# Shorter per-user gather list, with the overflow rows of each tile packed into one extra gather and routed by matmul through a shared PSUM bank

A Trainium2 kernel in raw Bass, reviewed for correctness before it was run.

## The reference

~~~python
import numpy as np
import jax
import jax.numpy as jnp
def _softmax(x, axis=-1):
    return jax.nn.softmax(x, axis=axis)
def _gelu(x):
    return jax.nn.gelu(x, approximate=True)
def _silu(x):
    return jax.nn.silu(x)
def _sigmoid(x):
    return jax.nn.sigmoid(x)
def _layernorm(x, axis=-1, eps=1e-05):
    m = jnp.mean(x, axis=axis, keepdims=True)
    v = jnp.var(x, axis=axis, keepdims=True)
    return (x - m) / jnp.sqrt(v + eps)
def _scatter_add(tgt, idx, src, axis=0):
    return tgt.at[idx].add(src)
def _segment_sum(src, seg, n):
    return jax.ops.segment_sum(src, seg, n)
kernel_name = 'mk_rec_standalone_d1_rec_r8_a6f00c'
def setup_inputs(seed: int=0):
    np.random.seed(seed)
    _w = jnp.asarray
    def _rec_inputs():
        import jax
        import jax.numpy as jnp
        _rk = jax.random.key(seed)
        r_sequence_ids = jax.random.randint(jax.random.fold_in(_rk, 1), (1024, 200), 35, 109962, jnp.int32)
        return r_sequence_ids
    r_sequence_ids = _rec_inputs()
    def _L0_rec_setup():
        import jax, jax.numpy as jnp
        import numpy as np
        N_ITEMS = 12500
        HIDDEN = 512
        BATCH = 64
        SEQ = 200
        key = jax.random.key(seed)
        k1, k2, k3 = jax.random.split(key, 3)
        sequence_ids = jax.random.randint(k1, (BATCH, SEQ), 0, 13750, dtype=jnp.int64 if jax.config.jax_enable_x64 else jnp.int32)
        emb_table = jax.random.normal(k2, (N_ITEMS, HIDDEN), dtype=jnp.float32) * 0.02
        proj_w = jax.random.normal(k3, (HIDDEN, N_ITEMS), dtype=jnp.float32) * 0.02
        proj_b = jnp.zeros((N_ITEMS,), dtype=jnp.float32)
        return {'sequence_ids': sequence_ids, 'emb_table': emb_table, 'proj_w': proj_w, 'proj_b': proj_b}
    _L0_rec_all = _L0_rec_setup()
    _L0_rec_in = {k: v for k, v in _L0_rec_all.items() if k in ('emb_table', 'proj_w', 'proj_b')}
    del _L0_rec_all
    return {'r_sequence_ids': r_sequence_ids, 'L0_rec_emb_table': _L0_rec_in['emb_table'], 'L0_rec_proj_w': _L0_rec_in['proj_w'], 'L0_rec_proj_b': _L0_rec_in['proj_b']}
def reference(r_sequence_ids, L0_rec_emb_table, L0_rec_proj_w, L0_rec_proj_b):
    import jax
    import jax.numpy as jnp
    def _L0_rec_ref(sequence_ids, emb_table, proj_w, proj_b):
        import jax, jax.numpy as jnp
        import numpy as np
        N_ITEMS = 12500
        HIDDEN = 512
        BATCH = 64
        SEQ = 200
        valid = sequence_ids < emb_table.shape[0]
        safe_ids = jnp.where(valid, sequence_ids, 0)
        seq_emb = emb_table[safe_ids]
        seq_emb = seq_emb * valid[..., None].astype(seq_emb.dtype)
        denom = jnp.maximum(valid.sum(axis=1, keepdims=True).astype(seq_emb.dtype), 1.0)
        user_repr = seq_emb.sum(axis=1) / denom
        logits = user_repr @ proj_w + proj_b
        return logits
    y = _L0_rec_ref(r_sequence_ids, L0_rec_emb_table, L0_rec_proj_w, L0_rec_proj_b)
    return y
_drawn_inputs = setup_inputs
def setup_inputs(seed=0):
    import zlib
    import numpy as np
    out = dict(_drawn_inputs(seed))
    spreads = {'L0_rec_proj_b': (0.0, 0.1)}
    factors = {'L0_rec_emb_table': 2.918, 'L0_rec_proj_w': 2.914}
    for name, (base, spread) in spreads.items():
        noise = np.random.default_rng([zlib.crc32(name.encode()), seed]).standard_normal(out[name].shape)
        drawn = base * np.exp(spread * noise) if base else spread * noise
        out[name] = jnp.asarray(drawn.astype(out[name].dtype))
    for name, factor in factors.items():
        out[name] = (out[name] * factor).astype(out[name].dtype)
    return out
~~~

## The kernel before

This version passed the check below.

~~~python
import concourse.bass as bass
from concourse import mybir
from contextlib import ExitStack
def mean_embedding_projection(nc, ids, table, proj, bias, out, FAST=36,
                              JOIN=(0, 12, 19, 24, 28, 31, 34, 37)):
    F32, F32R = mybir.dt.float32, mybir.dt.float32r
    I32, U32 = mybir.dt.int32, mybir.dt.uint32
    ALU, ACT, AX = mybir.AluOpType, mybir.ActivationFunctionType, mybir.AxisListType
    P = 128
    USERS, SEQ = ids.shape
    ITEMS, HID = table.shape
    TILES = USERS // P
    K = HID // P
    TOP = 8
    BW = 500
    NB = ITEMS // BW
    BACK = 2
    TURNS = TOP // BACK
    LISTED = -(-FAST // TOP) * TOP
    ROUNDS = LISTED // TOP
    RAW, SPLIT, BIAS, ROWS, LISTS, BANKS = 2, 5, 6, 12, 2, 6
    CH = 3
    COLS = FAST * TILES
    GROUP, STAGE = 2, 6
    AGAIN = LISTED - FAST
    MORE = -(-(SEQ - FAST) // TOP)
    KEY_OPS = 4
    SORT_OPS = KEY_OPS + 2 * ROUNDS
    SORT_FIRST, SORT_NEXT = (12, 15, 18, 21, 24), (3, 6, 9, 12, 15)
    SPLIT_FIRST = (2, 5, 8, 11, 14)
    TURN_AHEAD, MEAN_AHEAD, SUM_AHEAD = 2, 5, 6
    assert NB * BW == ITEMS and FAST % ROWS == 0 and ROWS % CH == 0 and STAGE * GROUP * BW >= TILES * SEQ
    assert len(SORT_FIRST) == len(SORT_NEXT) == ROUNDS and len(SPLIT_FIRST) == SPLIT
    start = [max(0, q - (SPLIT - 1)) if t else 0 for t, q in enumerate(JOIN)]
    LOADS = start[-1] + NB
    steps = []
    for q in range(LOADS):
        for t in range(1, TILES):
            if JOIN[t] == q:
                steps += [(x, t, 1) for x in range(start[t], q)]
        here = [t for t in range(TILES) if JOIN[t] <= q < start[t] + NB]
        steps.append((q, here[0], len(here)))
    units = [(q, first + m) for q, first, n in steps for m in range(n)]
    UNITS = len(units)
    assert UNITS == TILES * NB
    first_unit = [min(r for r, (x, _) in enumerate(units) if x == q) for q in range(LOADS)]
    last_unit = [max(r for r, (x, _) in enumerate(units) if x == q) for q in range(LOADS)]
    joined = [min(r for r, (_, x) in enumerate(units) if x == t) for t in range(TILES)]
    stores, at = [], 0
    for q, first, n in steps:
        for m in range(0, n, GROUP):
            stores.append((at + m, q, first + m, min(GROUP, n - m)))
        at += n
    def column_due(c):
        t, j = divmod(c, FAST)
        begin, end = max(0, joined[t - 1] - MEAN_AHEAD + 1), joined[t] - SUM_AHEAD
        return begin + (end - begin) * j // (FAST - 1)
    split_due = [None] * SPLIT + [min(last_unit[q - SPLIT] + 1, first_unit[q] - 1) for q in range(SPLIT, LOADS)]
    w_view = proj.rearrange("(k p) n -> p k n", p=P)
    out_view = out.rearrange("(m p) n -> p m n", p=P)
    ids_view = ids.rearrange("(m p) s -> p m s", p=P)
    bias_view = bias.rearrange("(b n) -> b n", n=BW)
    ctx = ExitStack()
    with ctx:
        def sb(name, shape, dt):
            return ctx.enter_context(nc.sbuf_tensor(name, shape, dt))
        def sem(name):
            return ctx.enter_context(nc.semaphore(name))
        ids_sb = sb("ids_sb", [P, TILES, SEQ], I32)
        shift = sb("shift", [P, SEQ], F32)
        key = sb("key", [P, SEQ], F32)
        top = sb("top", [P, LISTED], F32)
        index = sb("index", [P, LISTS, LISTED], U32)
        count = sb("count", [P, TILES], F32)
        count1 = sb("count1", [P, TILES], F32)
        inv_count = sb("inv_count", [P, TILES], F32)
        limit = sb("limit", [P, MORE], I32)
        over = sb("over", [P, TILES, MORE], F32)
        ones = sb("ones", [P, 1], F32)
        zero = sb("zero", [P, 1], F32)
        hit = sb("hit", [1, TILES, MORE], F32)
        rounds_f = sb("rounds_f", [1, 2 * TILES], F32)
        need = sb("need", [1, 2 * TILES], I32)
        rows = sb("rows", [P, ROWS, HID], F32)
        mean = sb("mean", [P, HID], F32)
        ident = sb("ident", [P, P], F32)
        mean_hi = sb("mean_hi", [P, TILES, K * P], F32R)
        mean_lo = sb("mean_lo", [P, TILES, K * P], F32R)
        fb_key = sb("fb_key", [P, SEQ + AGAIN], F32)
        fb_top = sb("fb_top", [P, TOP], F32)
        fb_index = sb("fb_index", [P, TOP], U32)
        fb_rows = sb("fb_rows", [P, BACK, HID], F32)
        w_raw = sb("w_raw", [P, RAW, K, BW], F32)
        w_hi = sb("w_hi", [P, SPLIT, K, BW], F32R)
        w_lo = sb("w_lo", [P, SPLIT, K, BW], F32R)
        bias_sb = sb("bias_sb", [P, BIAS, BW], F32)
        stage = sb("stage", [P, STAGE, GROUP, BW], F32)
        valid = stage[:].rearrange("p g m n -> p (g m n)")[:, 0:TILES * SEQ].rearrange("p (t s) -> p t s", t=TILES)
        acc = ctx.enter_context(nc.psum_tensor("acc", [P, BANKS, 512], F32))
        turned = ctx.enter_context(nc.psum_tensor("turned", [P, K * P], F32))
        sums = ctx.enter_context(nc.psum_tensor("sums", [P, HID], F32))
        overs = turned[0:1]
        s_ids0 = sem("first_ids_loaded")
        s_ids = sem("ids_loaded")
        s_const = sem("constants_set")
        s_ident = sem("identity_built")
        s_sort = sem("sort_steps")
        s_index = sem("index_ready")
        s_count = sem("count_steps")
        s_overs = sem("overs_summed")
        s_need = sem("needs_ready")
        s_zeroed = sem("groups_zeroed")
        s_rows = [sem(f"rows_gathered{i}") for i in range(ROWS)]
        s_summed = sem("columns_summed")
        s_mean = sem("means_ready")
        s_turned = sem("means_turned")
        s_mean_hi = sem("mean_hi_ready")
        s_mean_lo = sem("mean_lo_ready")
        s_fb = [sem(f"branch_steps{t}") for t in range(TILES)]
        s_fb_go = sem("branch_index_ready")
        s_fb_rows = sem("branch_rows_gathered")
        s_pool_passed = sem("pool_passed")
        s_dve_passed = sem("dve_passed")
        s_raw = [sem(f"w_loaded{i}") for i in range(RAW)]
        s_bias = [sem(f"bias_loaded{i}") for i in range(BIAS)]
        s_w_hi = sem("w_hi_ready")
        s_w_lo = sem("w_lo_ready")
        s_product = sem("products_done")
        s_moved = sem("banks_freed")
        s_stored = [sem(f"stored{i}") for i in range(STAGE)]
        block = ctx.enter_context(nc.Block())
        def further(engine, t):
            return (engine.value_load(need[0:1, t + TILES:t + TILES + 1], min_val=0, max_val=MORE),
                    engine.value_load(need[0:1, t:t + 1], min_val=0, max_val=MORE * TILES))
        @block.sync
        def _(sp):
            def load_w(q):
                if q >= RAW:
                    sp.wait_ge(s_w_lo, q - RAW + 1)
                sp.dma_start(w_raw[:, q % RAW], w_view[:, :, bass.ts(q % NB, BW)]).then_inc(s_raw[q % RAW], 16)
            def load_bias(q):
                if q >= BIAS:
                    sp.wait_ge(s_moved, last_unit[q - BIAS] + 1)
                sp.dma_start(bias_sb[:, q % BIAS],
                             bias_view[q % NB:q % NB + 1].to_broadcast([P, BW])).then_inc(s_bias[q % BIAS], 16)
            def store(g):
                r, q, first, n = stores[g]
                sp.wait_ge(s_moved, r + n)
                sp.dma_start(out_view[:, first:first + n, bass.ts(q % NB, BW)],
                             stage[:, g % STAGE, 0:n]).then_inc(s_stored[g % STAGE], 16)
            sp.dma_start(ids_sb[:, 0], ids_view[:, 0]).then_inc(s_ids0, 16)
            sp.dma_start(ids_sb[:, 1:], ids_view[:, 1:]).then_inc(s_ids, 16)
            for q in range(RAW):
                load_w(q)
            for q in range(BIAS):
                load_bias(q)
            for q in range(RAW, SPLIT + RAW):
                load_w(q)
            for r in range(UNITS):
                for g in range(len(stores)):
                    if stores[g][0] + stores[g][3] - 1 == r:
                        store(g)
                for q in range(SPLIT + RAW, LOADS):
                    if split_due[q - RAW] == r:
                        load_w(q)
                for q in range(BIAS, LOADS):
                    if last_unit[q - BIAS] == r:
                        load_bias(q)
            for i in range(STAGE):
                sp.wait_ge(s_stored[i], 16 * len(range(i, len(stores), STAGE)))
        @block.gpsimd
        def _(pool):
            def alone():
                pool.sem_inc(s_pool_passed, 1)
            pool.memset(ident[:], 0.0).then_inc(s_ident, 1)
            pool.wait_ge(s_ident, 1)
            pool.affine_select(out=ident[:], in_=ident[:], compare_op=ALU.not_equal, fill=1.0, base=0,
                               pattern=[[-1, P]], channel_multiplier=1).then_inc(s_ident, 1)
            pool.iota(limit[:], pattern=[[TOP, MORE]], base=FAST, channel_multiplier=0).then_inc(s_ident, 1)
            def gather(dst, column):
                return pool.indirect_dma_start(
                    out=dst, out_offset=None, in_=table,
                    in_offset=bass.IndirectOffsetOnAxis(ap=column, axis=0),
                    bounds_check=ITEMS - 1, oob_is_err=False)
            for t in range(TILES):
                for j in range(FAST):
                    c = FAST * t + j
                    if j % TOP == 0:
                        pool.wait_ge(s_index, ROUNDS * t + j // TOP + 1)
                    if c % CH == 0:
                        pool.wait_ge(s_zeroed, c // CH + 1)
                        alone()
                    elif j % TOP == 0:
                        alone()
                    gather(rows[:, c % ROWS], index[:, t % LISTS, j:j + 1]).then_inc(s_rows[c % ROWS], 16)
                pool.wait_ge(s_need, 1)
                rounds, rounds_before = further(pool, t)
                with pool.If(rounds > 0):
                    with pool.Fori(0, rounds) as r:
                        for turn in range(TURNS):
                            pool.wait_ge(s_fb_go, TURNS * (rounds_before + r) + (turn + 1))
                            alone()
                            for c in range(BACK):
                                gather(fb_rows[:, c], fb_index[:, BACK * turn + c:BACK * turn + c + 1]).then_inc(
                                    s_fb_rows, 16)
        @block.scalar
        def _(act):
            def clear(g):
                c = CH * g
                if c >= ROWS:
                    act.wait_ge(s_summed, c - ROWS + CH)
                nc.scalar.activation(rows[:, c % ROWS:c % ROWS + CH].rearrange("p c d -> p (c d)"),
                                     zero[:, 0:1].to_broadcast([P, CH * HID]), ACT.Copy).then_inc(s_zeroed, 1)
            def w_high(q):
                if q >= SPLIT:
                    act.wait_ge(s_product, last_unit[q - SPLIT] + 1)
                act.wait_ge(s_raw[q % RAW], 16 * (q // RAW + 1))
                nc.scalar.activation(w_hi[:, q % SPLIT], w_raw[:, q % RAW], ACT.Copy).then_inc(s_w_hi, 1)
            def mean_high(t):
                act.wait_ge(s_turned, t + 1)
                nc.scalar.activation(mean_hi[:, t], turned[:], ACT.Copy).then_inc(s_mean_hi, 1)
            act.wait_ge(s_const, 1)
            ring = ROWS // CH
            for g in range(ring):
                clear(g)
            w_high(0)
            w_high(1)
            for g in range(FAST // CH):
                clear(g + ring)
                if 2 + g < SPLIT:
                    w_high(2 + g)
            mean_high(0)
            for r in range(UNITS):
                for q in range(SPLIT, LOADS):
                    if split_due[q] == r + 1:
                        w_high(q)
                for g in range(FAST // CH, COLS // CH - ring):
                    if column_due(CH * g + CH - 1) == r:
                        clear(g + ring)
                if r + TURN_AHEAD + 1 in joined[1:]:
                    mean_high(joined.index(r + TURN_AHEAD + 1))
        @block.vector
        def _(dve):
            def alone():
                dve.sem_inc(s_dve_passed, 1)
            def keys(dst, t, step, at):
                dve.tensor_scalar(shift[:], ids_sb[:, t], 0.0, float(ITEMS), ALU.is_lt, ALU.mult).then_inc(step, 1)
                dve.wait_ge(step, at + 1)
                dve.tensor_tensor(dst, shift[:], ids_sb[:, t], ALU.add).then_inc(step, 1)
                dve.wait_ge(step, at + 2)
                dve.tensor_scalar(dst, dst, 0.0, -1.0, ALU.max, ALU.mult).then_inc(step, 1)
                dve.wait_ge(step, at + 3)
                dve.tensor_scalar(dst, dst, float(ITEMS), 0.0, ALU.add, ALU.max).then_inc(step, 1)
                dve.wait_ge(step, at + 4)
            def sort(t, r):
                at = SORT_OPS * t
                if r == 0:
                    keys(key[:], t, s_sort, at)
                eight = top[:, TOP * r:TOP * (r + 1)]
                dve.max(eight, key[:]).then_inc(s_sort, 1)
                dve.wait_ge(s_sort, at + KEY_OPS + 2 * r + 1)
                dve.tensor_scalar(index[:, t % LISTS, TOP * r:TOP * (r + 1)], eight, -1.0, float(ITEMS),
                                  ALU.mult, ALU.add).then_inc(s_index, 1)
                dve.match_replace(key[:], eight, key[:], -1.0).then_inc(s_sort, 1)
                dve.wait_ge(s_sort, at + KEY_OPS + 2 * r + 2)
            def add_further(t):
                rounds, rounds_before = further(dve, t)
                with dve.If(rounds > 0):
                    keys(fb_key[:, 0:SEQ], t, s_fb[t], 0)
                    at = KEY_OPS
                    for r in range(ROUNDS):
                        dve.max(fb_top[:], fb_key[:, 0:SEQ]).then_inc(s_fb[t], 1)
                        dve.wait_ge(s_fb[t], at + 2 * r + 1)
                        dve.match_replace(fb_key[:, 0:SEQ], fb_top[:], fb_key[:, 0:SEQ], -1.0).then_inc(s_fb[t], 1)
                        dve.wait_ge(s_fb[t], at + 2 * r + 2)
                    at += 2 * ROUNDS + 1
                    dve.tensor_copy(fb_key[:, SEQ:], fb_top[:, TOP - AGAIN:]).then_inc(s_fb[t], 1)
                    dve.wait_ge(s_fb[t], at)
                    per_round = 2 * TURNS + 2
                    with dve.Fori(0, rounds) as r:
                        step = per_round * r + at
                        dve.max(fb_top[:], fb_key[:]).then_inc(s_fb[t], 1)
                        dve.wait_ge(s_fb[t], step + 1)
                        alone()
                        dve.match_replace(fb_key[:], fb_top[:], fb_key[:], -1.0).then_inc(s_fb[t], 1)
                        dve.tensor_scalar(fb_index[:], fb_top[:], -1.0, float(ITEMS), ALU.mult, ALU.add)
                        for turn in range(TURNS):
                            dve.memset(fb_rows[:], 0.0).then_inc(s_fb_go, 1)
                            done = TURNS * (rounds_before + r) + (turn + 1)
                            dve.wait_ge(s_fb_rows, 16 * BACK * done)
                            for c in range(BACK):
                                dve.tensor_tensor(sums[:], sums[:], fb_rows[:, c], ALU.add).then_inc(s_fb[t], 1)
                                dve.wait_ge(s_fb[t], step + (2 + BACK * turn + c + 1))
                            alone()
            def add_column(c):
                t, j = divmod(c, FAST)
                dve.wait_ge(s_rows[c % ROWS], 16 * (c // ROWS + 1))
                if j == 0:
                    if t:
                        dve.wait_ge(s_mean, t)
                    dve.tensor_copy(sums[:], rows[:, c % ROWS]).then_inc(s_summed, 1)
                else:
                    dve.wait_ge(s_summed, c)
                    dve.tensor_tensor(sums[:], sums[:], rows[:, c % ROWS], ALU.add).then_inc(s_summed, 1)
            def mean_of(t):
                dve.wait_ge(s_summed, FAST * (t + 1))
                add_further(t)
                if t:
                    dve.wait_ge(s_turned, t)
                dve.tensor_scalar(mean[:], sums[:], inv_count[:, t:t + 1], None, ALU.mult).then_inc(s_mean, 1)
            def mean_low(t):
                dve.wait_ge(s_mean_hi, t + 1)
                dve.tensor_tensor(mean_lo[:, t], turned[:], mean_hi[:, t].bitcast(F32), ALU.subtract).then_inc(
                    s_mean_lo, 1)
            def w_low(q):
                dve.wait_ge(s_w_hi, q + 1)
                dve.tensor_tensor(w_lo[:, q % SPLIT], w_raw[:, q % RAW], w_hi[:, q % SPLIT].bitcast(F32),
                                  ALU.subtract).then_inc(s_w_lo, 1)
            def move_out(r):
                q, _ = units[r]
                g = max(x for x in range(len(stores)) if stores[x][0] <= r)
                if r == first_unit[q]:
                    dve.wait_ge(s_bias[q % BIAS], 16 * (q // BIAS + 1))
                if r == stores[g][0] and g >= STAGE:
                    dve.wait_ge(s_stored[g % STAGE], 16 * (g // STAGE))
                dve.wait_ge(s_product, r + 1)
                dve.tensor_tensor(stage[:, g % STAGE, r - stores[g][0]], acc[:, r % BANKS, 0:BW],
                                  bias_sb[:, q % BIAS], ALU.add).then_inc(s_moved, 1)
            dve.memset(zero[:], 0.0).then_inc(s_const, 1)
            dve.memset(ones[:], 1.0).then_inc(s_const, 1)
            dve.wait_ge(s_ids0, 16)
            for r in range(ROUNDS):
                sort(0, r)
            dve.wait_ge(s_ids, 16)
            dve.tensor_scalar(valid, ids_sb[:], float(ITEMS), None, ALU.is_lt).then_inc(s_count, 1)
            dve.wait_ge(s_count, 1)
            dve.tensor_reduce(count[:], valid, AX.X, ALU.add).then_inc(s_count, 1)
            dve.wait_ge(s_count, 2)
            dve.wait_ge(s_ident, 3)
            dve.tensor_tensor(over[:], count[:].rearrange("p (t o) -> p t o", o=1).to_broadcast([P, TILES, MORE]),
                              limit[:].rearrange("p (o r) -> p o r", o=1).to_broadcast([P, TILES, MORE]),
                              ALU.is_gt).then_inc(s_count, 1)
            dve.tensor_scalar(count1[:], count[:], 1.0, None, ALU.max).then_inc(s_count, 1)
            dve.wait_ge(s_count, 4)
            dve.reciprocal(inv_count[:], count1[:]).then_inc(s_count, 1)
            for c in range(FAST):
                add_column(c)
                if c == 3:
                    dve.wait_ge(s_count, 5)
                    dve.wait_ge(s_overs, 1)
                    dve.tensor_scalar(hit[:].rearrange("o t r -> o (t r)"), overs[0:1, 0:TILES * MORE], 1.0, None,
                                      ALU.min).then_inc(s_count, 1)
                    dve.wait_ge(s_count, 6)
                    dve.memset(rounds_f[:, 0:1], 0.0)
                    for t in range(1, TILES):
                        dve.tensor_reduce(rounds_f[:, t:t + 1], hit[:, 0:t].rearrange("o t r -> o (t r)"), AX.X, ALU.add)
                    dve.tensor_reduce(rounds_f[:, TILES:], hit[:], AX.X, ALU.add).then_inc(s_count, 1)
                    dve.wait_ge(s_count, 7)
                    dve.tensor_copy(need[:], rounds_f[:]).then_inc(s_need, 1)
                    dve.wait_ge(s_need, 1)
                if c in SPLIT_FIRST:
                    w_low(SPLIT_FIRST.index(c))
                if c in SORT_FIRST:
                    sort(1, SORT_FIRST.index(c))
            mean_of(0)
            mean_low(0)
            for r in range(UNITS):
                move_out(r)
                for q in range(SPLIT, LOADS):
                    if split_due[q] == r:
                        w_low(q)
                for c in range(FAST, COLS):
                    if column_due(c) == r:
                        add_column(c)
                        t, j = divmod(c, FAST)
                        if j in SORT_NEXT and t + 1 < TILES:
                            sort(t + 1, SORT_NEXT.index(j))
                if r + MEAN_AHEAD in joined[1:]:
                    mean_of(joined.index(r + MEAN_AHEAD))
                if r + TURN_AHEAD + 1 in joined[1:]:
                    mean_low(joined.index(r + TURN_AHEAD + 1))
        @block.tensor
        def _(pe):
            def turn(t):
                pe.wait_ge(s_mean, t + 1)
                if t:
                    pe.wait_ge(s_mean_lo, t)
                for k in range(K):
                    last = nc.tensor.transpose(turned[:, k * P:(k + 1) * P], mean[:, k * P:(k + 1) * P], ident[:])
                last.then_inc(s_turned, 1)
            pe.wait_ge(s_count, 3)
            pe.wait_ge(s_const, 2)
            nc.tensor.matmul(overs[0:1, 0:TILES * MORE], ones[:], over[:].rearrange("p t r -> p (t r)"),
                             start=True, stop=True).then_inc(s_overs, 1)
            pe.wait_ge(s_ident, 2)
            pe.wait_ge(s_need, 1)
            turn(0)
            for r in range(UNITS):
                q, t = units[r]
                if r + TURN_AHEAD in joined[1:]:
                    turn(joined.index(r + TURN_AHEAD))
                if r == joined[t]:
                    pe.wait_ge(s_mean_lo, t + 1)
                if r == first_unit[q]:
                    pe.wait_ge(s_w_lo, q + 1)
                if r >= BANKS:
                    pe.wait_ge(s_moved, r - BANKS + 1)
                bank = acc[:, r % BANKS, 0:BW]
                for k in range(K):
                    hi, lo = (x[:, t, k * P:(k + 1) * P] for x in (mean_hi, mean_lo))
                    high, low = (x[:, q % SPLIT, k] for x in (w_hi, w_lo))
                    nc.tensor.matmul(bank, hi, high, start=k == 0, stop=False)
                    nc.tensor.matmul(bank, hi, low, start=False, stop=False)
                    last = nc.tensor.matmul(bank, lo, high, start=False, stop=k == K - 1)
                last.then_inc(s_product, 1)
_INS = ["r_sequence_ids", "L0_rec_emb_table", "L0_rec_proj_w", "L0_rec_proj_b"]
def kernel(**inputs):
    import numpy as _np
    import concourse.bacc as _bacc
    from concourse import mybir as _mybir
    from concourse.bass_utils import run_bass_kernel_spmd as _run
    nc = _bacc.Bacc("TRN2", target_bir_lowering=False, num_devices=1)
    arrays, args = {}, []
    for name in _INS:
        a = _np.ascontiguousarray(inputs[name])
        arrays[f"in_{name}_dram"] = a
        args.append(nc.dram_tensor(f"in_{name}_dram", a.shape, _mybir.dt.from_np(a.dtype), kind="ExternalInput").ap())
    shape = (arrays["in_r_sequence_ids_dram"].shape[0], arrays["in_L0_rec_proj_w_dram"].shape[1])
    args.append(nc.dram_tensor("out_0_dram", shape, _mybir.dt.float32, kind="ExternalOutput").ap())
    mean_embedding_projection(nc, *args)
    r = _run(nc, [arrays], core_ids=[0])
    return r.results[0]["out_0_dram"]
~~~

## The change

The change cuts the gathered columns per 128-user tile from 36 to 26. The ids that users hold beyond 26 are packed into at most 128 shared slots, fetched with one extra gather, and added back to their users through a 0/1 selection matmul. Slot positions come from a bf16 prefix-sum matmul over the excess counts. A tile falls back to the existing branch when a user has more than 40 ids or the slots do not suffice. With fewer columns to gather, tiles join the projection earlier, and the bias ring shrinks to make room for the new buffers.

~~~diff
--- before.py
+++ after.py
@@ -1,10 +1,10 @@
 import concourse.bass as bass
 from concourse import mybir
 from contextlib import ExitStack
-def mean_embedding_projection(nc, ids, table, proj, bias, out, FAST=36,
-                              JOIN=(0, 12, 19, 24, 28, 31, 34, 37)):
-    F32, F32R = mybir.dt.float32, mybir.dt.float32r
+def mean_embedding_projection(nc, ids, table, proj, bias, out, FAST=26,
+                              JOIN=(0, 11, 16, 20, 23, 25, 27, 29)):
+    F32, F32R, BF16 = mybir.dt.float32, mybir.dt.float32r, mybir.dt.bfloat16
     I32, U32 = mybir.dt.int32, mybir.dt.uint32
     ALU, ACT, AX = mybir.AluOpType, mybir.ActivationFunctionType, mybir.AxisListType
     P = 128
     USERS, SEQ = ids.shape
@@ -15,23 +15,27 @@
     BW = 500
     NB = ITEMS // BW
     BACK = 2
     TURNS = TOP // BACK
+    ROUNDS = 5
+    SORTED = ROUNDS * TOP
+    REST = SORTED - FAST
+    REST_AT = 18
     LISTED = -(-FAST // TOP) * TOP
-    ROUNDS = LISTED // TOP
-    RAW, SPLIT, BIAS, ROWS, LISTS, BANKS = 2, 5, 6, 12, 2, 6
-    CH = 3
+    RAW, SPLIT, BIAS, ROWS, LISTS, BANKS = 2, 5, 4, 12, 2, 6
+    CH = 2
     COLS = FAST * TILES
     GROUP, STAGE = 2, 6
     AGAIN = LISTED - FAST
     MORE = -(-(SEQ - FAST) // TOP)
     KEY_OPS = 4
     SORT_OPS = KEY_OPS + 2 * ROUNDS
-    SORT_FIRST, SORT_NEXT = (12, 15, 18, 21, 24), (3, 6, 9, 12, 15)
-    SPLIT_FIRST = (2, 5, 8, 11, 14)
-    TURN_AHEAD, MEAN_AHEAD, SUM_AHEAD = 2, 5, 6
-    assert NB * BW == ITEMS and FAST % ROWS == 0 and ROWS % CH == 0 and STAGE * GROUP * BW >= TILES * SEQ
-    assert len(SORT_FIRST) == len(SORT_NEXT) == ROUNDS and len(SPLIT_FIRST) == SPLIT
+    SORT_NEXT, SELECT_NEXT, LIST_NEXT, SLOTS_NEXT = (1, 3, 5, 7, 9), 11, 16, 21
+    SPLIT_FIRST = (0, 2, 4, 7, 10)
+    TURN_AHEAD, MEAN_AHEAD, REST_AHEAD, SUM_AHEAD = 2, 4, 5, 6
+    VALUES, PLACE, TOTALS, BEFORE = P, P + REST, 2 * P, 2 * P + 2 * TILES
+    assert NB * BW == ITEMS and FAST % CH == 0 and ROWS % CH == 0 and STAGE * GROUP * BW >= TILES * SEQ
+    assert len(SORT_NEXT) == ROUNDS and len(SPLIT_FIRST) == SPLIT and PLACE < TOTALS
     start = [max(0, q - (SPLIT - 1)) if t else 0 for t, q in enumerate(JOIN)]
     LOADS = start[-1] + NB
     steps = []
     for q in range(LOADS):
@@ -68,10 +72,10 @@
             return ctx.enter_context(nc.semaphore(name))
         ids_sb = sb("ids_sb", [P, TILES, SEQ], I32)
         shift = sb("shift", [P, SEQ], F32)
         key = sb("key", [P, SEQ], F32)
-        top = sb("top", [P, LISTED], F32)
-        index = sb("index", [P, LISTS, LISTED], U32)
+        top = sb("top", [P, SORTED], F32)
+        index = sb("index", [P, LISTS, SORTED], U32)
         count = sb("count", [P, TILES], F32)
         count1 = sb("count1", [P, TILES], F32)
         inv_count = sb("inv_count", [P, TILES], F32)
         limit = sb("limit", [P, MORE], I32)
@@ -80,8 +84,29 @@
         zero = sb("zero", [P, 1], F32)
         hit = sb("hit", [1, TILES, MORE], F32)
         rounds_f = sb("rounds_f", [1, 2 * TILES], F32)
         need = sb("need", [1, 2 * TILES], I32)
+        many = sb("many", [P, 2 * TILES], BF16)
+        fits = sb("fits", [P, TILES], F32)
+        misses = sb("misses", [P, TILES], F32)
+        rest = sb("rest", [P, TILES], BF16)
+        before = sb("before", [P, TILES], F32)
+        through = sb("through", [P, TILES], F32)
+        ones_b = sb("ones_b", [P, P], BF16)
+        earlier = sb("earlier", [P, P], BF16)
+        slot_row = sb("slot_row", [P, P], I32)
+        slot_col = sb("slot_col", [P, 1], I32)
+        slots = sb("slots", [P, P], F32)
+        own_slot = sb("own_slot", [P, 1], F32)
+        below = sb("below", [P, P], F32)
+        select = sb("select", [P, P], F32)
+        placed = sb("placed", [P, LISTS, P], F32)
+        rank = sb("rank", [P, 1], F32)
+        chosen = sb("chosen", [P, REST], F32)
+        value = sb("value", [P, 1], F32)
+        rest_index = sb("rest_index", [P, LISTS], U32)
+        rest_rows = sb("rest_rows", [P, HID], F32)
+        rest_mean = sb("rest_mean", [P, HID], F32)
         rows = sb("rows", [P, ROWS, HID], F32)
         mean = sb("mean", [P, HID], F32)
         ident = sb("ident", [P, P], F32)
         mean_hi = sb("mean_hi", [P, TILES, K * P], F32R)
@@ -98,15 +123,26 @@
         valid = stage[:].rearrange("p g m n -> p (g m n)")[:, 0:TILES * SEQ].rearrange("p (t s) -> p t s", t=TILES)
         acc = ctx.enter_context(nc.psum_tensor("acc", [P, BANKS, 512], F32))
         turned = ctx.enter_context(nc.psum_tensor("turned", [P, K * P], F32))
         sums = ctx.enter_context(nc.psum_tensor("sums", [P, HID], F32))
-        overs = turned[0:1]
+        overs = sums[0:1]
         s_ids0 = sem("first_ids_loaded")
         s_ids = sem("ids_loaded")
         s_const = sem("constants_set")
         s_ident = sem("identity_built")
         s_sort = sem("sort_steps")
         s_index = sem("index_ready")
+        s_totals = sem("totals_summed")
+        s_before = sem("places_summed")
+        s_select = sem("select_steps")
+        s_listed = sem("rests_listed")
+        s_placed = sem("places_ready")
+        s_slot = sem("slot_steps")
+        s_rest_index = sem("rest_index_ready")
+        s_rest_zeroed = sem("rest_rows_zeroed")
+        s_rest_rows = sem("rest_rows_gathered")
+        s_rest = sem("rests_summed")
+        s_rest_mean = sem("rest_means_ready")
         s_count = sem("count_steps")
         s_overs = sem("overs_summed")
         s_need = sem("needs_ready")
         s_zeroed = sem("groups_zeroed")
@@ -176,16 +212,27 @@
             pool.wait_ge(s_ident, 1)
             pool.affine_select(out=ident[:], in_=ident[:], compare_op=ALU.not_equal, fill=1.0, base=0,
                                pattern=[[-1, P]], channel_multiplier=1).then_inc(s_ident, 1)
             pool.iota(limit[:], pattern=[[TOP, MORE]], base=FAST, channel_multiplier=0).then_inc(s_ident, 1)
+            pool.iota(slot_row[:], pattern=[[1, P]], base=0, channel_multiplier=0).then_inc(s_ident, 1)
+            pool.iota(slot_col[:], pattern=[[1, 1]], base=0, channel_multiplier=1).then_inc(s_ident, 1)
+            pool.memset(ones_b[:], 1.0).then_inc(s_ident, 1)
+            pool.wait_ge(s_ident, 6)
+            pool.affine_select(out=earlier[:], in_=ones_b[:], compare_op=ALU.is_ge, fill=0.0, base=-1,
+                               pattern=[[1, P]], channel_multiplier=-1).then_inc(s_ident, 1)
             def gather(dst, column):
                 return pool.indirect_dma_start(
                     out=dst, out_offset=None, in_=table,
                     in_offset=bass.IndirectOffsetOnAxis(ap=column, axis=0),
                     bounds_check=ITEMS - 1, oob_is_err=False)
             for t in range(TILES):
                 for j in range(FAST):
                     c = FAST * t + j
+                    if j == REST_AT:
+                        pool.wait_ge(s_rest_index, t + 1)
+                        pool.wait_ge(s_rest_zeroed, t + 1)
+                        alone()
+                        gather(rest_rows[:], rest_index[:, t % LISTS:t % LISTS + 1]).then_inc(s_rest_rows, 16)
                     if j % TOP == 0:
                         pool.wait_ge(s_index, ROUNDS * t + j // TOP + 1)
                     if c % CH == 0:
                         pool.wait_ge(s_zeroed, c // CH + 1)
@@ -218,23 +265,47 @@
                 nc.scalar.activation(w_hi[:, q % SPLIT], w_raw[:, q % RAW], ACT.Copy).then_inc(s_w_hi, 1)
             def mean_high(t):
                 act.wait_ge(s_turned, t + 1)
                 nc.scalar.activation(mean_hi[:, t], turned[:], ACT.Copy).then_inc(s_mean_hi, 1)
+            def clear_rest(t):
+                if t:
+                    act.wait_ge(s_rest, t)
+                nc.scalar.activation(rest_rows[:], zero[:, 0:1].to_broadcast([P, HID]), ACT.Copy).then_inc(s_rest_zeroed, 1)
+            def place(t):
+                act.wait_ge(s_rest_index, t + 1)
+                nc.scalar.activation(placed[:, t % LISTS], turned[:, 0:P], ACT.Copy).then_inc(s_placed, 1)
+            def rest_share(t):
+                act.wait_ge(s_rest, t + 1)
+                nc.scalar.activation(rest_mean[:], turned[:], ACT.Copy,
+                                     scale=inv_count[:, t:t + 1]).then_inc(s_rest_mean, 1)
             act.wait_ge(s_const, 1)
             ring = ROWS // CH
             for g in range(ring):
                 clear(g)
+            clear_rest(0)
             w_high(0)
             w_high(1)
+            place(0)
             for g in range(FAST // CH):
                 clear(g + ring)
-                if 2 + g < SPLIT:
-                    w_high(2 + g)
+                if 1 <= g < SPLIT - 1:
+                    w_high(1 + g)
+            place(1)
+            rest_share(0)
+            clear_rest(1)
             mean_high(0)
             for r in range(UNITS):
                 for q in range(SPLIT, LOADS):
                     if split_due[q] == r + 1:
                         w_high(q)
+                for t in range(1, TILES - 1):
+                    if column_due(FAST * t + SLOTS_NEXT) + 1 == r:
+                        place(t + 1)
+                if r + REST_AHEAD + 1 in joined[1:]:
+                    t = joined.index(r + REST_AHEAD + 1)
+                    rest_share(t)
+                    if t + 1 < TILES:
+                        clear_rest(t + 1)
                 for g in range(FAST // CH, COLS // CH - ring):
                     if column_due(CH * g + CH - 1) == r:
                         clear(g + ring)
                 if r + TURN_AHEAD + 1 in joined[1:]:
@@ -267,14 +338,14 @@
                 rounds, rounds_before = further(dve, t)
                 with dve.If(rounds > 0):
                     keys(fb_key[:, 0:SEQ], t, s_fb[t], 0)
                     at = KEY_OPS
-                    for r in range(ROUNDS):
+                    for r in range(LISTED // TOP):
                         dve.max(fb_top[:], fb_key[:, 0:SEQ]).then_inc(s_fb[t], 1)
                         dve.wait_ge(s_fb[t], at + 2 * r + 1)
                         dve.match_replace(fb_key[:, 0:SEQ], fb_top[:], fb_key[:, 0:SEQ], -1.0).then_inc(s_fb[t], 1)
                         dve.wait_ge(s_fb[t], at + 2 * r + 2)
-                    at += 2 * ROUNDS + 1
+                    at += 2 * (LISTED // TOP) + 1
                     dve.tensor_copy(fb_key[:, SEQ:], fb_top[:, TOP - AGAIN:]).then_inc(s_fb[t], 1)
                     dve.wait_ge(s_fb[t], at)
                     per_round = 2 * TURNS + 2
                     with dve.Fori(0, rounds) as r:
@@ -301,14 +372,34 @@
                     dve.tensor_copy(sums[:], rows[:, c % ROWS]).then_inc(s_summed, 1)
                 else:
                     dve.wait_ge(s_summed, c)
                     dve.tensor_tensor(sums[:], sums[:], rows[:, c % ROWS], ALU.add).then_inc(s_summed, 1)
+            def choose(t):
+                if t:
+                    dve.wait_ge(s_listed, t)
+                dve.tensor_scalar(below[:], slots[:], through[:, t:t + 1], None, ALU.is_lt).then_inc(s_select, 1)
+                dve.wait_ge(s_select, 2 * t + 1)
+                dve.scalar_tensor_tensor(select[:], slots[:], before[:, t:t + 1], below[:], ALU.is_ge,
+                                         ALU.mult).then_inc(s_select, 1)
+            def fill_slots(t):
+                dve.wait_ge(s_listed, t + 1)
+                dve.tensor_scalar(rank[:], turned[:, PLACE:PLACE + 1], -1.0, own_slot[:], ALU.mult, ALU.add).then_inc(s_slot, 1)
+                dve.wait_ge(s_slot, 3 * t + 1)
+                dve.scalar_tensor_tensor(chosen[:], slots[:, 0:REST], rank[:], turned[:, VALUES:VALUES + REST],
+                                         ALU.is_equal, ALU.mult).then_inc(s_slot, 1)
+                dve.wait_ge(s_slot, 3 * t + 2)
+                dve.tensor_reduce(value[:], chosen[:], AX.X, ALU.add).then_inc(s_slot, 1)
+                dve.wait_ge(s_slot, 3 * t + 3)
+                dve.tensor_scalar(rest_index[:, t % LISTS:t % LISTS + 1], value[:], -1.0, float(ITEMS),
+                                  ALU.mult, ALU.add).then_inc(s_rest_index, 1)
             def mean_of(t):
                 dve.wait_ge(s_summed, FAST * (t + 1))
                 add_further(t)
                 if t:
                     dve.wait_ge(s_turned, t)
-                dve.tensor_scalar(mean[:], sums[:], inv_count[:, t:t + 1], None, ALU.mult).then_inc(s_mean, 1)
+                dve.wait_ge(s_rest_mean, t + 1)
+                dve.scalar_tensor_tensor(mean[:], sums[:], inv_count[:, t:t + 1], rest_mean[:], ALU.mult,
+                                         ALU.add).then_inc(s_mean, 1)
             def mean_low(t):
                 dve.wait_ge(s_mean_hi, t + 1)
                 dve.tensor_tensor(mean_lo[:, t], turned[:], mean_hi[:, t].bitcast(F32), ALU.subtract).then_inc(
                     s_mean_lo, 1)
@@ -335,34 +426,57 @@
             dve.tensor_scalar(valid, ids_sb[:], float(ITEMS), None, ALU.is_lt).then_inc(s_count, 1)
             dve.wait_ge(s_count, 1)
             dve.tensor_reduce(count[:], valid, AX.X, ALU.add).then_inc(s_count, 1)
             dve.wait_ge(s_count, 2)
-            dve.wait_ge(s_ident, 3)
+            dve.tensor_scalar(many[:, 0:TILES], count[:], -float(FAST), 0.0, ALU.add, ALU.max).then_inc(s_count, 1)
+            dve.tensor_scalar(many[:, TILES:], count[:], float(SORTED), None, ALU.is_gt).then_inc(s_count, 1)
+            dve.tensor_scalar(count1[:], count[:], 1.0, None, ALU.max).then_inc(s_count, 1)
+            dve.wait_ge(s_ident, 7)
             dve.tensor_tensor(over[:], count[:].rearrange("p (t o) -> p t o", o=1).to_broadcast([P, TILES, MORE]),
                               limit[:].rearrange("p (o r) -> p o r", o=1).to_broadcast([P, TILES, MORE]),
                               ALU.is_gt).then_inc(s_count, 1)
-            dve.tensor_scalar(count1[:], count[:], 1.0, None, ALU.max).then_inc(s_count, 1)
-            dve.wait_ge(s_count, 4)
+            dve.tensor_copy(slots[:], slot_row[:])
+            dve.tensor_copy(own_slot[:], slot_col[:])
+            dve.wait_ge(s_count, 5)
             dve.reciprocal(inv_count[:], count1[:]).then_inc(s_count, 1)
+            dve.wait_ge(s_totals, 1)
+            dve.tensor_scalar(misses[:], turned[:, TOTALS + TILES:TOTALS + 2 * TILES], 0.5, None, ALU.is_lt).then_inc(s_count, 1)
+            dve.wait_ge(s_count, 8)
+            dve.scalar_tensor_tensor(fits[:], turned[:, TOTALS:TOTALS + TILES], P + 0.5, misses[:], ALU.is_lt,
+                                     ALU.mult).then_inc(s_count, 1)
+            dve.wait_ge(s_count, 9)
+            dve.tensor_tensor(rest[:], many[:, 0:TILES], fits[:], ALU.mult).then_inc(s_count, 1)
+            dve.tensor_scalar(misses[:], fits[:], -1.0, 1.0, ALU.mult, ALU.add).then_inc(s_count, 1)
+            dve.wait_ge(s_overs, 1)
+            dve.tensor_scalar(hit[:].rearrange("o t r -> o (t r)"), overs[0:1, 0:TILES * MORE], 1.0, None,
+                              ALU.min).then_inc(s_count, 1)
+            dve.wait_ge(s_before, 1)
+            dve.tensor_copy(before[:], turned[:, BEFORE:BEFORE + TILES]).then_inc(s_count, 1)
+            dve.wait_ge(s_count, 13)
+            dve.tensor_tensor(through[:], before[:], rest[:], ALU.add).then_inc(s_count, 1)
+            dve.wait_ge(s_count, 14)
+            choose(0)
+            dve.tensor_tensor(hit[:], hit[:], misses[0:1].rearrange("o (t r) -> o t r", r=1).to_broadcast([1, TILES, MORE]),
+                              ALU.mult).then_inc(s_count, 1)
+            fill_slots(0)
             for c in range(FAST):
                 add_column(c)
-                if c == 3:
-                    dve.wait_ge(s_count, 5)
-                    dve.wait_ge(s_overs, 1)
-                    dve.tensor_scalar(hit[:].rearrange("o t r -> o (t r)"), overs[0:1, 0:TILES * MORE], 1.0, None,
-                                      ALU.min).then_inc(s_count, 1)
-                    dve.wait_ge(s_count, 6)
+                if c in SPLIT_FIRST:
+                    w_low(SPLIT_FIRST.index(c))
+                if c == 1:
+                    dve.wait_ge(s_count, 15)
                     dve.memset(rounds_f[:, 0:1], 0.0)
                     for t in range(1, TILES):
                         dve.tensor_reduce(rounds_f[:, t:t + 1], hit[:, 0:t].rearrange("o t r -> o (t r)"), AX.X, ALU.add)
                     dve.tensor_reduce(rounds_f[:, TILES:], hit[:], AX.X, ALU.add).then_inc(s_count, 1)
-                    dve.wait_ge(s_count, 7)
+                    dve.wait_ge(s_count, 16)
                     dve.tensor_copy(need[:], rounds_f[:]).then_inc(s_need, 1)
                     dve.wait_ge(s_need, 1)
-                if c in SPLIT_FIRST:
-                    w_low(SPLIT_FIRST.index(c))
-                if c in SORT_FIRST:
-                    sort(1, SORT_FIRST.index(c))
+                if c - 8 in SORT_NEXT:
+                    sort(1, SORT_NEXT.index(c - 8))
+                if c == SLOTS_NEXT:
+                    choose(1)
+            fill_slots(1)
             mean_of(0)
             mean_low(0)
             for r in range(UNITS):
                 move_out(r)
@@ -372,10 +486,15 @@
                 for c in range(FAST, COLS):
                     if column_due(c) == r:
                         add_column(c)
                         t, j = divmod(c, FAST)
-                        if j in SORT_NEXT and t + 1 < TILES:
-                            sort(t + 1, SORT_NEXT.index(j))
+                        if t + 1 < TILES:
+                            if j in SORT_NEXT:
+                                sort(t + 1, SORT_NEXT.index(j))
+                            if j == SELECT_NEXT:
+                                choose(t + 1)
+                            if j == SLOTS_NEXT:
+                                fill_slots(t + 1)
                 if r + MEAN_AHEAD in joined[1:]:
                     mean_of(joined.index(r + MEAN_AHEAD))
                 if r + TURN_AHEAD + 1 in joined[1:]:
                     mean_low(joined.index(r + TURN_AHEAD + 1))
@@ -387,17 +506,46 @@
                     pe.wait_ge(s_mean_lo, t)
                 for k in range(K):
                     last = nc.tensor.transpose(turned[:, k * P:(k + 1) * P], mean[:, k * P:(k + 1) * P], ident[:])
                 last.then_inc(s_turned, 1)
-            pe.wait_ge(s_count, 3)
+            def list_rest(t):
+                pe.wait_ge(s_select, 2 * t + 2)
+                if t == 1:
+                    pe.wait_ge(s_placed, t)
+                    pe.wait_ge(s_rest_index, t)
+                if t > 1:
+                    pe.wait_ge(s_mean_lo, t - 1)
+                nc.tensor.transpose(turned[:, 0:P], select[:], ident[:])
+                nc.tensor.matmul(turned[:, VALUES:VALUES + REST], select[:], top[:, FAST:SORTED], start=True, stop=True)
+                nc.tensor.matmul(turned[:, PLACE:PLACE + 1], select[:], before[:, t:t + 1],
+                                 start=True, stop=True).then_inc(s_listed, 1)
+            def sum_rest(t):
+                pe.wait_ge(s_rest_rows, 16 * (t + 1))
+                pe.wait_ge(s_placed, min(t + 2, TILES))
+                pe.wait_ge(s_rest_index, min(t + 2, TILES))
+                if t + 1 == TILES:
+                    pe.wait_ge(s_mean_lo, t)
+                nc.tensor.matmul(turned[:], placed[:, t % LISTS], rest_rows[:], start=True, stop=True).then_inc(s_rest, 1)
+            pe.wait_ge(s_count, 6)
             pe.wait_ge(s_const, 2)
+            pe.wait_ge(s_ident, 7)
+            nc.tensor.matmul(turned[:, TOTALS:TOTALS + 2 * TILES], ones_b[:], many[:], start=True, stop=True).then_inc(s_totals, 1)
             nc.tensor.matmul(overs[0:1, 0:TILES * MORE], ones[:], over[:].rearrange("p t r -> p (t r)"),
                              start=True, stop=True).then_inc(s_overs, 1)
-            pe.wait_ge(s_ident, 2)
-            pe.wait_ge(s_need, 1)
+            pe.wait_ge(s_count, 10)
+            nc.tensor.matmul(turned[:, BEFORE:BEFORE + TILES], earlier[:], rest[:], start=True, stop=True).then_inc(s_before, 1)
+            pe.wait_ge(s_count, 14)
+            list_rest(0)
+            list_rest(1)
+            sum_rest(0)
             turn(0)
             for r in range(UNITS):
                 q, t = units[r]
+                for x in range(1, TILES - 1):
+                    if column_due(FAST * x + LIST_NEXT) + 1 == r:
+                        list_rest(x + 1)
+                if r + REST_AHEAD in joined[1:]:
+                    sum_rest(joined.index(r + REST_AHEAD))
                 if r + TURN_AHEAD in joined[1:]:
                     turn(joined.index(r + TURN_AHEAD))
                 if r == joined[t]:
                     pe.wait_ge(s_mean_lo, t + 1)
~~~

## The check

The check is the build for the chip, then a run in the instruction-level simulator with its race detector on. The run must end, and the outputs must be finite and agree with the reference within bounds. The ways it can end:

A. it passes
B. a data race: two accesses to the same memory (SBUF, PSUM or DRAM) that nothing orders, a PSUM bank conflict among them
C. a semaphore race: a wait that different increments can meet, or an increment or clear that is not ordered with a wait and can change what the wait sees
D. deadlock or hang: instructions wait on each other for ever, whether the build finds the cycle, the simulator stops, or the run times out
E. NaN or inf turns up in an output or on the way
F. wrong values: finite, but they differ from the reference by more than the check allows
G. a read of memory that was never written or still holds another tile's data, or an access out of bounds
H. the build refuses the kernel: no space, an operand or instruction that the hardware rules do not allow, or a check of the builder such as low-precision accumulation
I. the chip stops the program with an error

## The review, before the run

**`turned` (one PSUM bank) deserves the least trust.** PE, ACT and DVE all use it, so every handover needs an edge.
- Start: the totals matmul, then DVE reads as count steps 8 and 9. PE waits `s_count` 10 for the prefix matmul. DVE copies `before` at step 13, and PE waits 14.
- `list_rest(t)` raises `s_listed`. `fill_slots(t)` reads and raises `s_rest_index`. `place(t)` waits on that, so the DVE and ACT reads never overlap.
- `list_rest(1)` waits `s_placed` 1. `sum_rest(t)` waits `min(t + 2, TILES)` on both semaphores, so `place(t+1)` has finished.
- `rest_share(t)` waits `s_rest`. `turn(t)` waits `s_mean`, which follows `s_rest_mean`.
- `mean_low(t)` waits `s_mean_hi`. `list_rest(t+2)` waits `s_mean_lo` t+1, and the last `sum_rest` waits `s_mean_lo` 7.

Each matmul here is its own start/stop group, so bits cleared by a later start lose no partial sum.

**Schedule order.** `joined` = 0, 11, 25, 41, 57, 71, 85, 101.
- Tightest is t=1, where `column_due` is j//5. `choose(2)` is at DVE r=2, `list_rest(2)` at PE r=4, `fill_slots(2)` at DVE r=4, and `place(2)` at ACT r=5.
- `rest_share(1)` is also at ACT r=5 but follows `place` in the code. `sum_rest(1)` is at PE r=6.
- Later tiles have more room: for t=2 these are list 16, place 18, sum 20.
- `w_high(q)` runs at ACT r = `last_unit[q-5]` and waits for that same unit, never a later one. No cycle forms.

**Prologue.** `w_low(0)` needs `w_high(0)`, issued before `place(0)`. `w_high(2)` to `w_high(4)` follow clears that need 4, 6 and 8 summed columns. Their `w_low` calls come at c=4, 7 and 10. No cycle.

**Bias ring of 4.** Catch-up units reuse the bias of q-4, which shares q's slot. `last_unit[q-4] < first_unit[q]` holds: 11<15, 25<29, 41<45, 57<61, 71<75, 85<89, 101<105. The reload waits `s_moved`.

**Counts.** There are 6+13+85 = 104 clears for 104 groups. `s_rest_index` and `s_placed` reach 8. `SORT_OPS` = 14. `s_ident` reaches 7 and `s_count` 16. `s_rest_rows` has one gather in flight.

**Reuse.**
- `top`: `fill_slots(t)` waits `s_listed` before `sort(t+1)` starts.
- `select`: `choose(t)` waits `s_listed` t.
- `rest_rows`: `clear_rest` waits `s_rest`.
- `rest_index` and `placed`: two copies. `list_rest(t+2)` follows `sum_rest(t)` on PE.
- `rest_mean`: `sum_rest(t)` follows `turn(t-1)`, which waited for the mean that read it.
- `sums`: the `overs` result is read after `s_overs`, before DVE's first column overwrites it.
- The `slots` and `own_slot` copies carry no increment, but later DVE steps are waited on. The old code relied on the same in-order completion for `rounds_f`.

**Values.** `earlier[p,i]` is 1 for i>p, giving an exclusive prefix. Excess counts are at most 174, exact in bf16. Keys up to 12500 go through fp32 matmuls with a single nonzero term. An empty slot yields value 0 and index 12500, which is out of bounds, so its row stays zero. About 77±17 excess ids per tile fit in 128 slots. A tile that does not fit has `rest` = 0 and keeps its `hit`, so the branch adds everything once (32 removed, 6 restored).

**Build.** SBUF is about 211,032 bytes per partition plus padding. The Trainium skill's SBUF page gives about 208 KiB usable (212,992), so it fits narrowly. PSUM uses 8 banks. No DVE instruction has two PSUM tensor inputs. New forms that carry some risk are `ACT.Copy` with a pointer scale, the mixed immediate/pointer `tensor_scalar`, and bf16 outputs.

A 0.82, B 0.04, C 0.01, D 0.03, E 0.01, F 0.03, G 0.01, H 0.04, I 0.01

Forecast: A

## The result

The version passed the check. It also gave the right result on a Trainium2 chip.

## An earlier try

An earlier version of this change failed with a data race:

~~~text
PsumBankConflict: PSUM bank conflict (core 0): DVE READ(turned) and the earlier PE WRITE(turned) both use PSUM bank 6, partitions 0-31, and nothing orders them: the earlier instruction is PE instruction #2 and engine DVE is only synchronized with PE instructions through #1. Two engines may not access one 2048-byte PSUM bank within the same 32-partition quadrant at the same time, reads included and whether or not their bytes overlap (here partitions 0-0 on PE and 0-127 on DVE): the bank is one single-ported RAM per partition and the hardware does not arbitrate. On trn2 the NEFF runs to completion and NRT reports TRAINIUM_NC_ERROR_TYPE_PSUM_COLLISION (NRT_EXEC_COMPLETED_WITH_ERR, code 1004), a colliding read can return corrupted data and a colliding Activation or DVE write is mostly dropped; measured for every pairing of a PE write, an Activation read or write and a DVE read or write in one block, clean across quadrants and across banks. Order the two with a semaphore wait, or put them on different banks. (neuron-cc's scheduler fences such pairs, in a pass concourse does not run; Tile serializes the accesses to each PSUM bank.)
[cut]
~~~

From that version to this one:

~~~diff
--- before.py
+++ after.py
@@ -124,7 +124,7 @@
         acc = ctx.enter_context(nc.psum_tensor("acc", [P, BANKS, 512], F32))
         turned = ctx.enter_context(nc.psum_tensor("turned", [P, K * P], F32))
         sums = ctx.enter_context(nc.psum_tensor("sums", [P, HID], F32))
-        overs = turned[0:1]
+        overs = sums[0:1]
         s_ids0 = sem("first_ids_loaded")
         s_ids = sem("ids_loaded")
         s_const = sem("constants_set")
@@ -271,7 +271,7 @@
                     act.wait_ge(s_rest, t)
                 nc.scalar.activation(rest_rows[:], zero[:, 0:1].to_broadcast([P, HID]), ACT.Copy).then_inc(s_rest_zeroed, 1)
             def place(t):
-                act.wait_ge(s_listed, t + 1)
+                act.wait_ge(s_rest_index, t + 1)
                 nc.scalar.activation(placed[:, t % LISTS], turned[:, 0:P], ACT.Copy).then_inc(s_placed, 1)
             def rest_share(t):
                 act.wait_ge(s_rest, t + 1)
@@ -283,8 +283,8 @@
                 clear(g)
             clear_rest(0)
             w_high(0)
+            w_high(1)
             place(0)
-            w_high(1)
             for g in range(FAST // CH):
                 clear(g + ring)
                 if 1 <= g < SPLIT - 1:
@@ -298,7 +298,7 @@
                     if split_due[q] == r + 1:
                         w_high(q)
                 for t in range(1, TILES - 1):
-                    if column_due(FAST * t + LIST_NEXT) + 1 == r:
+                    if column_due(FAST * t + SLOTS_NEXT) + 1 == r:
                         place(t + 1)
                 if r + REST_AHEAD + 1 in joined[1:]:
                     t = joined.index(r + REST_AHEAD + 1)
~~~

## Why

**What the earlier try decides.** It stopped on `DVE READ(turned) and the earlier PE WRITE(turned) both use PSUM bank 6`, with the PE write on partition 0 only.

- A one-partition output in that part of the PE code is the `overs` matmul, issued directly after the totals matmul. DVE waits only `s_totals` 1 before it reads totals for `misses` and `fits`, so the overs write could land during either read.
- The report does not say which read. Different columns do not help, because two engines collide on the same bank and quadrant whichever bytes they touch, as the Trainium skill's PSUM page states.
- Now `overs = sums[0:1]` puts that write in another bank. There DVE reads it after `dve.wait_ge(s_overs, 1)`, and DVE's own first column overwrites it later, after `dve.wait_ge(s_count, 13)` has covered the read.

**Two readers of one bank.** The same revision changed `place` to `act.wait_ge(s_rest_index, t + 1)`.

- With the old wait on `s_listed`, ACT's copy and DVE's `fill_slots` would both start from the same event with nothing to order them, so they could read `turned` at the same time.
- `s_rest_index` is raised by the last step of `fill_slots`, after its reads of `turned`, so the two reads now follow each other.
- The printed report is cut, so no run above shows this pair being flagged.

**PE coming back to `turned`.** Every PE write waits for the last reader.

- The prefix matmul waits `s_count` 10; the reads of totals are steps 8 and 9.
- `list_rest(0)` waits `s_count` 14; the copy of `before` is step 13.
- `sum_rest(t)` waits `min(t + 2, TILES)` on `s_placed` and `s_rest_index`, because `list_rest(t+1)` has already used the bank.
- The last tile has no later list, so `if t + 1 == TILES` adds the wait on `s_mean_lo`. In this schedule it repeats an order that PE already has: at unit 85, which is `joined[6]`, PE waits `s_mean_lo` 7, and `sum_rest(7)` comes later, at r=96.
- `turn(t)` waits `s_mean`, and `mean_of` waits `s_rest_mean`, which follows ACT's read.

**Order on ACT.** `place(2)` and `rest_share(1)` both fall at r=5: `column_due(47)` is 4, plus 1, and 11 − 6 is 5. In code order `place(2)` comes first. Swapped, `rest_share(1)` would wait for `sum_rest(1)`, which waits for `s_placed` 3, which `place(2)` behind it would raise: a deadlock (not run).

**The bias ring of 4.** Catch-up at JOIN 11 reuses biases 7 to 10, exactly four slots. The reload for 11 waits `s_moved` 12, and bias 11 is first needed at unit 15. With three slots, bias 10 would wait for unit 11 to be moved out, while unit 10 waits for bias 10 (not run).

**Values.**
- `select` gives each slot at most one user. Each output of the key and place matmuls therefore has at most one nonzero term.
- An empty slot gives value 0 and index 12500. `bounds_check=ITEMS - 1` skips it, and `clear_rest` has left its row zero.
- The excess counts are at most 174, which bf16 holds exactly.
- `rest_rows` has one gather in flight, since the next needs `s_rest_zeroed`, raised after `s_rest`. So `16 * (t + 1)` cannot be met early.

**Not settled.** With about 77 excess ids expected per tile and 128 slots, the branch for tiles that do not fit may never have run on these ids. Its accounting (32 keys removed, 6 restored, `rest` zero) holds by reading only. The slips marked not run are reasoned from the code.

## On a chip

The version also gave the right result on a Trainium2 chip, so the simulator's verdict was borne out there for these inputs. What stays open is a tile that falls back, with a user above 40 ids or more excess than slots, since nothing shown says that branch was taken; this rests on the stated result and on the code.

## The review in hindsight

The forecast was right, at 0.82 for A. The step that decided it was following `turned` through all three engines and finding an edge for each handover. In particular, "`place(t)` waits on that, so the DVE and ACT reads never overlap" rests on one of the lines that the revision changed. Treating two reads from different engines as a hazard was correct for this chip.

One thing is left unsaid, though the list is right as it stands, since `overs` is no longer in `turned`. The list for the start goes from "the totals matmul, then DVE reads as count steps 8 and 9" straight to the prefix matmul, and passes over the `overs` matmul that PE issues in between. That was the place where the earlier try failed. What keeps it apart from DVE's reads of the totals now is that `overs` is a slice of `sums`. The review covers the result's later reading under Reuse, but does not say that a different bank is what separates this write from DVE's reads of the totals.

The tightest-schedule numbers for t=1 and the remark that `rest_share(1)` "follows `place` in the code" were also needed, since the opposite order would close a cycle.

## What to carry to other kernels

When a change packs several small results into one PSUM bank, list every access to that bank by every engine in code order, and look for an ordering, direct or through other waits, between each pair on different engines, two reads included. A semaphore on one matmul says nothing about the next matmul that PE issues into the same bank. Possible remedies are to make the later write wait for the reader, to make the reader wait for the later write, or to move the unrelated result to another bank, as this revision did with `overs`; the new bank then needs the same check.
